# A change to a kernel

A Trainium2 kernel in raw Bass. Each change is traced through the code before it is run; then its result is given, and at the end why.

## The inputs

From the reference program:

~~~python
kernel_name = 'mk_flamingo_gated_d1_seqx_r4_1186a5'
~~~

The reference program's inputs, by name, type and shape:

~~~text
x: float32 [32, 256, 256]
ctx_2048: float32 [32, 77, 512]
g_xattn: float32 [1]
g_ffn: float32 [1]
L0_xattn_Wq: float32 [256, 1024]
L0_xattn_Wkv: float32 [512, 2048]
L0_xattn_null_kv: float32 [2, 64]
L0_xattn_Wout: float32 [1024, 256]
L0_xattn_ln_scale: float32 [256]
L0_xattn_ln_bias: float32 [256]
L0_ffn_Wr: float32 [256, 32]
L0_ffn_br: float32 [32]
L0_ffn_Wg_s: float32 [256, 128]
L0_ffn_bg_s: float32 [128]
L0_ffn_Wu_s: float32 [256, 128]
L0_ffn_bu_s: float32 [128]
L0_ffn_Wd_s: float32 [128, 256]
L0_ffn_bd_s: float32 [256]
L0_ffn_Wg: float32 [32, 256, 128]
L0_ffn_bg: float32 [32, 128]
L0_ffn_Wu: float32 [32, 256, 128]
L0_ffn_bu: float32 [32, 128]
L0_ffn_Wd: float32 [32, 128, 256]
L0_ffn_bd: float32 [32, 256]
~~~

## The kernel

This version passes the check below. Parts that the changes do not touch are left out, as marked.

~~~python
from contextlib import ExitStack
import concourse.bass as bass
from concourse import mybir
F32 = mybir.dt.float32
F32R = mybir.dt.float32r
I32 = mybir.dt.int32
U32 = mybir.dt.uint32
ACT = mybir.ActivationFunctionType
ALU = mybir.AluOpType
AX = mybir.AxisListType
P = 128
B, N, D = 32, 256, 256
M, CTX = 77, 512
J = M + 1
HEADS, DH = 16, 64
INNER = HEADS * DH
PAIRS = HEADS // 2
HP = PAIRS // 2
TT = N // P
DC, CC = D // P, CTX // P
T = B * N
# ... lines 22 to 24 left out
I = 128
# ... lines 26 to 28 left out
PAGE = 512
PQ = PAGE // P
PAGES = T * TOPK // PAGE + ROUTED
ROW = D + ROUTED
FILLS = PAGES // 4
DENSE = T // PAGE
# ... lines 35 to 44 left out
CRING = ["K00", "K01", "C4"] + [f"K0{i}" for i in range(2, PAIRS)] + [f"K1{i}" for i in range(PAIRS)] + [
    "V00", "V01", "V10", "V11", "C0", "V20", "V21", "C1", "V30", "V31", "C2", "V40", "V41", "C3"]
CBANK = 8
PIECE, STAGES = 1024, 4
COLS = PIECE // CC
CTURN = -(-len(CRING) // CBANK) * CBANK
# ... lines 51 to 62 stand in the diff
               "Q3": ["slot"], "PV1a": ["key"], "PV1b": ["weight"]}
ROUTE = ["biased", "logits", "top", "without_top", "mask", "divisor", "affinity", "picked", "total", "placed", "next_end",
         "total_safe", "opened", "over", "page", "total_inv", "moved", "owner", "page_shift", "over_shift", "cursor", "grown",
         "slot", "scaled_inv", "key", "page_end", "top_key", "weight", "kept"]
def runs(name, b):
    if name[0] == "-":
        return False
    if name in ("N2", "L", "R"):
# ... lines 71 to 76 left out
def nth(names, name, b):
    return (b + 1) * len(names) + (names.index(name) + 1)
# ... lines 79 to 82 left out
def routed(name, b):
    return (b - 2) * len(ROUTE) + ROUTE.index(name) + 1
# ... lines 85 to 95 left out
def context_phase(nc, ctx, dram, wq, wo):
    def sb(name, shape, dt=F32):
        return ctx.enter_context(nc.sbuf_tensor(name, shape, dt))
    def sem(name):
        return ctx.enter_context(nc.semaphore(name))
    ident = sb("ident0", [P, P])
    wkv = [sb(f"wkv_{s}", [P, CC, 2 * INNER], F32R) for s in "hl"]
    stage = [sb(f"stage{i}", [P, PIECE]) for i in range(STAGES)]
    rows = sb("ctx_rows", [P, CTILES, CTX])
    ctxT = [sb(f"ctxT_{s}", [P, CC, CROWS], F32R) for s in "hl"]
    keys = [[sb(f"keys{i}_{s}", [P, CBATCHES, KPART, 2 * J], F32R) for s in "hl"] for i in range(KSLOTS)]
    null_k = sb("null_k", [P, 1])
    values = [sb(f"values{i}", [P, 2, INNER], F32R) for i in range(VSLOTS)]
# ... lines 109 to 141 left out
    def value_rows(unit):
        g, t = divmod(unit, CTILES)
        first, parts = t * P, []
# ... lines 145 to 152 left out
    with nc.Block() as block:
        @block.sync
        def _(sp):
# ... lines 156 to 168 left out
            with nc.allow_non_contiguous_dma(reason="one column of 64 elements"):
                for half, _ in halves:
                    sp.dma_start(null_k[half, :], dram["null_kv"][0:1, :].rearrange("a d -> d a")).then_inc(null_loaded, 16)
            def step(g):
                for name in CRING:
                    if not made_in(name, g):
                        continue
                    if name[0] == "K" and int(name[2]) % KPART == KPART - 1:
                        i, unit = int(name[1]), key_unit(name, g)
                        first = int(name[2]) // KPART * KPART * 2 * J
# ... lines 179 to 202 left out
            for i in range(KSLOTS):
                sp.wait_ge(keys_stored[i], 32 * len(range(i, CGROUPS * CBLOCKS * (PAIRS // KPART), KSLOTS)))
        @block.gpsimd
        def _(pool):
            pool.memset(ident[:, :], 0.0).then_inc(made, 1)
# ... lines 208 to 215 left out
        def _(act):
# ... lines 217 to 221 left out
            def step(g):
                for name in CRING:
# ... lines 224 to 227 left out
                    ps = bank(name)
                    if name[0] == "K":
                        pair, unit = int(name[2]), key_unit(name, g)
# ... lines 231 to 235 left out
                    elif name[0] == "V":
                        t, half, unit = int(name[1]), int(name[2]), value_unit(name, g)
# ... lines 238 to 264 left out
        def _(dve):
            skip, signal = counted(CRING, lo)
            def split_low(i):
                _, dst, factor = pieces[i]
                dve.wait_ge(w_hi, i + 1)
                dve.scalar_tensor_tensor(out=dst[1], in0=staged(i), scalar=factor, in1=dst[0].bitcast(F32),
                                         op0=ALU.mult, op1=ALU.subtract).then_inc(w_lo, 1)
            def step(g):
                for name in CRING:
# ... lines 274 to 276 left out
                    ps = bank(name)
# ... lines 278 to 288 left out
                    else:
                        t, half = int(name[1]), int(name[2])
# ... lines 291 to 310 left out
        def _(pe):
# ... lines 312 to 323 left out
            def step(g):
                for name in CRING:
# ... lines 326 to 329 left out
                    ps, i = bank(name), int(name[1])
# ... lines 331 to 336 left out
                    elif name[0] == "K":
# ... lines 338 to 341 left out
                        col = int(name[2]) * P
# ... lines 343 to 345 left out
                    else:
                        if name == "V00" and g == 0:
                            pe.wait_ge(w_lo, 2 * CC)
                        col = INNER + int(name[2]) * 512
                        for c in range(CC):
                            last = split_product(pe, ps[0:size(i), :], [t[:, c, i * P:i * P + size(i)] for t in ctxT],
                                                 [w[:, c, col:col + 512] for w in wkv], c == 0, c == CC - 1)
# ... lines 353 to 359 left out
def attention_phase(nc, ctx, dram, wq, wo, opened_by, rows, kept_index, ahead):
    def sb(name, shape, dt=F32):
        return ctx.enter_context(nc.sbuf_tensor(name, shape, dt))
    def sem(name):
        return ctx.enter_context(nc.semaphore(name))
    ident = sb("ident", [P, P])
# ... lines 366 to 369 left out
    null_v = sb("null_v", [1, DH])
    null_rows = sb("null_rows", [1, 2, HEADS, DH], F32R)
    x_in = sb("x_in", [P, TT, D])
    x_res = sb("x_res", [P, TT, D])
# ... lines 374 to 385 stand in the diff
    stats = [sb(f"stats{i}", [P, TT, 6]) for i in range(3)]
    mean_var = [sb(f"mean_var{i}", [P, TT, 2]) for i in range(3)]
    minus_half = sb("minus_half", [P, TT])
# ... lines 389 to 395 left out
    x2T = [sb(f"x2T_{s}", [P, DC, N], F32R) for s in "hl"]
# ... lines 397 to 402 left out
    shared_row_split = [sb(f"shared_row_{s}", [1, D], F32R) for s in "hl"]
    before = sb("before", [P, P], F32R)
# ... lines 405 to 428 left out
    over = sb("over", [P, TT, ROUTED])
    over_shift = sb("over_shift", [P, TT, ROUTED])
    slot = sb("slot", [P, TT, ROUTED])
# ... lines 432 to 438 stand in the diff
    null_loaded, null_hi, null_lo, null_stored = sem("null_v_loaded"), sem("null_v_hi"), sem("null_v_lo"), sem("null_v_stored")
    gate_ready, rows_ready = sem("gate_ready"), sem("rows_ready")
    x_loaded, res_loaded = sem("x_loaded"), sem("res_loaded")
    keys_loaded = sem("keys_loaded")
    values_loaded = [sem(f"values_loaded{i}") for i in range(2)]
# ... lines 444 to 451 left out
    ring_full, ring_hi, ring_lo = sem("ring_full"), sem("ring_hi"), sem("ring_lo")
    sim_full, max_done, exp_done = sem("sim_full"), sem("max_done"), sem("exp_done")
    inv_done, probs_ready = sem("inv_done"), sem("probs_ready")
    stats_done, aggregated, var_done, eps_done, rstd_done, shift_done, applied = (
        [sem(f"{n}{i}") for i in range(3)] for n in ("stats_done", "aggregated", "var_done", "eps_done", "rstd_done", "shift_done", "applied"))
    biased, scaled, summed = sem("biased"), sem("scaled"), sem("summed")
    x_tiles = dram["x"].rearrange("b (t p) d -> b p t d", p=P)
# ... lines 459 to 468 stand in the diff
        return ring[RING.index(name) % NBANK]
    def scores(u):
        return sim[u % 2][:, :, 0:4 * J].rearrange("p a (h j) -> p a h j", j=J)
    def destination(name):
        ps = bank(name)
# ... lines 474 to 484 stand in the diff
        q = HP * int(name[2]) + 2 * "ab".index(name[3])
        return by_two, [t[:, q:q + 2, :] for t in outT]
    with nc.Block() as block:
        @block.sync
        def _(sp):
            def load_keys(batch):
                for part, name in zip(kT, ("keys_h", "keys_l")):
# ... lines 492 to 507 stand in the diff
                if b == 0:
                    sp.wait_ge(blank_made, 1)
                else:
                    sp.wait_ge(filled[i], 16 * b)
                pages = fills_by(b) - fills_by(b - 1)
                first = (FLIGHT * fills_by(b - 1) + i * pages) * PAGE
                sp.dma_start(dram["pages"][first:first + pages * PAGE, :].rearrange("(a p q) f -> p a q f", p=P, q=PQ),
                             blank[:, :, :].unsqueeze(1).broadcast_to([P, pages, PQ, ROW])).then_inc(filled[i], 16)
# ... lines 516 to 518 left out
            sp.dma_start(gate[:, 0:1], dram["g_xattn"].unsqueeze(0).broadcast_to([P, 1])).then_inc(const_loaded, 16)
            sp.dma_start(scale_row[:, :], dram["ln_scale"].unsqueeze(0).broadcast_to([P, D])).then_inc(const_loaded, 16)
            sp.dma_start(bias_row[:, :], dram["ln_bias"].unsqueeze(0).broadcast_to([P, D])).then_inc(const_loaded, 16)
            sp.dma_start(router[:, :, :], dram["Wr"].rearrange("(c p) e -> p c e", p=P)).then_inc(const_loaded, 16)
            sp.dma_start(router_bias[:, :], dram["br"].unsqueeze(0).broadcast_to([P, ROUTED])).then_inc(const_loaded, 16)
            sp.dma_start(gate2[:, 0:1], dram["g_ffn"].unsqueeze(0).broadcast_to([P, 1])).then_inc(const_loaded, 16)
            def load_ahead():
# ... lines 526 to 530 left out
                sp.dma_start(shared_row[:, :], dram["bd_s"].unsqueeze(0)).then_inc(ahead_loaded, 16)
                with nc.allow_non_contiguous_dma(reason="two columns of 128 elements"):
                    for i, name in enumerate(("bg_s", "bu_s")):
                        sp.dma_start(ahead["shared_bias"][:, i:i + 1], dram[name].unsqueeze(1)).then_inc(ahead_loaded, 16)
            def step(b, par, h):
# ... lines 536 to 545 left out
                if -1 <= b <= B - 2:
                    if b == -1:
                        sp.wait_ge(null_lo, 1)
                        sp.dma_start(dram["values"][:, M, :].unsqueeze(0),
                                     null_rows[:, :, :, :].rearrange("p s h d -> p (s h d)").bitcast(F32).unsqueeze(1)
                                     .broadcast_to([1, B, 2 * INNER])).then_inc(null_stored, 16)
                        sp.wait_ge(null_stored, 16)
                        sp.wait_ge(zeroed, 1)
                    elif b >= 1:
                        sp.wait_ge(ring_full, nth(RING, "PV1b", b - 1))
                    load_values(b + 1)
                fill_pages(b, 1)
                if 0 <= b <= B - 2:
                    sp.wait_ge(sim_full, UNITS * (b + 1))
                    load_keys(b + 1)
                if 2 <= b <= B + 1:
                    sp.wait_ge(ring_lo, nth(EVICTED, "N2", b))
                    for cols, part in zip(x2_cols, x2T):
                        sp.dma_start(cols[:, :, (b - 2) * N:(b - 1) * N], part[:, :, :].bitcast(F32)).then_inc(x2_stored, 16)
                fill_pages(b, 2)
                if 1 <= b <= B:
                    sp.wait_ge(summed, b)
                    sp.dma_start(x1_tiles[b - 1], x1[1 - par][:, :, :]).then_inc(x1_stored[1 - par], 16)
# ... lines 569 to 583 left out
            for i, part in enumerate(shared_row_split):
                sp.dma_start(ahead["bias_stack"][3 * ROUTED + i:3 * ROUTED + i + 1, :].bitcast(F32), part[:, :].bitcast(F32)).then_inc(stack_placed, 16)
# ... lines 586 to 588 left out
        def _(pool):
            pool.memset(ident[:, :], 0.0).then_inc(made, 1)
            pool.wait_ge(made, 1)
            pool.affine_select(out=ident[:, :], in_=ident[:, :], compare_op=ALU.not_equal, fill=1.0, base=0,
                               pattern=[[-1, P]], channel_multiplier=1).then_inc(made, 1)
            pool.memset(minus_half[:, :], -0.5).then_inc(made, 1)
            for i, eps in enumerate((LN_EPS, OUT_EPS, LN_EPS)):
# ... lines 596 to 604 stand in the diff
                pool.memset(ahead["bias_stack"][:, :].bitcast(F32), 0.0).then_inc(stack_cleared, 1)
                pool.memset(triangle[:, :], 1.0).then_inc(routing_set, 1)
                pool.wait_ge(routing_set, 1)
                pool.affine_select(out=triangle[:, :], in_=triangle[:, :], compare_op=ALU.is_gt, fill=0.0, base=0,
# ... lines 609 to 616 left out
            def make_rstd(i, batch):
# ... lines 618 to 622 left out
                pool.tensor_tensor(shift[i][:, :], minus_mean[i][:, :], rstd[i][:, :], ALU.mult).then_inc(shift_done[i], 1)
# ... lines 624 to 629 left out
            def step(b, par, h):
                scatters = 3 <= b <= B
                if 1 <= b <= B:
# ... lines 633 to 635 left out
                    if b >= 3:
                        pool.wait_ge(x1_stored[1 - par], 16 * (h - 1 + par))
# ... lines 638 to 649 left out
                if 1 <= b <= B:
                    pool.wait_ge(applied[1], b)
                    pool.tensor_tensor(z[:, :, :], z[:, :, :], scale_row[:, :].unsqueeze(1).broadcast_to([P, TT, D]),
                                       ALU.mult).then_inc(scaled, 1)
                    pool.wait_ge(scaled, b)
                    pool.tensor_tensor(x1[1 - par][:, :, :], x1[1 - par][:, :, :], z[:, :, :], ALU.add).then_inc(summed, 1)
# ... lines 656 to 669 left out
        def _(act):
# ... lines 671 to 676 left out
            def exp(u, b):
                act.wait_ge(max_done, UNITS * b + u + 1)
                if UNITS * b + u >= 2:
                    act.wait_ge(probs_ready, UNITS * b + u - 1)
# ... lines 681 to 684 left out
            def high(name, b):
                if not runs(name, b):
                    return skip()
                act.wait_ge(ring_full, nth(RING, name, b))
# ... lines 689 to 697 left out
            def step(b, par, h):
                here = 0 <= b <= B - 1
                if b == -2:
                    act.wait_ge(null_loaded, 16)
                    act.activation(null_rows[:, 0, :, :], null_v[:, :].unsqueeze(1).broadcast_to([1, HEADS, DH]), ACT.Copy).then_inc(null_hi, 1)
# ... lines 703 to 710 left out
                if -1 <= b <= B - 2:
                    if b >= 0:
                        act.wait_ge(ring_full, nth(RING, "X", b - 1))
                    apply(0, xn, lambda t: x_in[:, t, :], b + 1)
                if 2 <= b <= B + 1:
                    if b - 2 >= BUFFERS:
                        act.wait_ge(scattered[(b - 2) % BUFFERS], 16 * TT * TOPK * ((b - 2) // BUFFERS))
                    apply(2, buffer(b - 2)[:, :, 0:D], lambda t: x1[par][:, t, :], b - 2)
                if here:
                    exp(0, b)
                    exp(1, b)
                if b < -1:
                    return
                for name in EVICTED:
# ... lines 725 to 731 stand in the diff
                        if b >= 2:
                            act.wait_ge(summed, b - 1)
                        apply(1, z, lambda t: bank("Ob")[:, t * D:(t + 1) * D], b - 1)
                    if name == "Q1" and 2 <= b <= B + 1:
# ... lines 736 to 739 left out
        def _(dve):
            skip, signal = counted(EVICTED, ring_lo)
            def prepare():
                dve.wait_ge(gate_ready, 2)
                for row in (scale_row, bias_row):
                    dve.tensor_scalar(row[:, :], row[:, :], gate[:, 1:2], None, ALU.mult).then_inc(rows_ready, 1)
                dve.wait_ge(router_hi, 1)
                dve.tensor_tensor(router_w[:, :, 1, :], router[:, :, :], router_w[:, :, 0, :].bitcast(F32), ALU.subtract).then_inc(router_lo, 1)
            def maximum(u, b):
                dve.wait_ge(sim_full, UNITS * b + u + 1)
                dve.tensor_reduce(minus_max[u][:, :].rearrange("p (a h) -> p a h", a=2), scores(u), AX.X,
                                  ALU.max, negate=True).then_inc(max_done, 1)
            def normalise(u, b):
                n = UNITS * b + u
                dve.wait_ge(exp_done, n + 1)
                dve.reciprocal(row_inv[u][:, :], row_sum[u][:, :]).then_inc(inv_done, 1)
# ... lines 756 to 767 stand in the diff
                for t in range(TT):
                    last = dve.bn_stats(stats[i][:, t, :], src(t))
                last.then_inc(stats_done[i], 1)
                dve.wait_ge(stats_done[i], batch + 1)
# ... lines 772 to 775 left out
                dve.tensor_scalar(minus_mean[i][:, :], mean_var[i][:, :, 0], -1.0, None, ALU.mult).then_inc(var_done[i], 1)
            def each_tile(row):
                return row[:, :].unsqueeze(1).broadcast_to([P, TT, ROUTED])
            def made_by(step, b):
                dve.wait_ge(route_made, routed(step, b))
            def route(gap, b, par, h):
                if gap == "L":
                    dve.wait_ge(ring_full, nth(RING, "L", b))
                    if b >= 3:
                        dve.wait_ge(exp_logits_done, b - 2)
                    parts = bank("L")[:, 0:2 * TT * ROUTED].rearrange("p (t a e) -> p a t e", t=TT, a=2)
                    dve.tensor_tensor(logits[:, :, :], parts[:, 0], router_bias[:, :].unsqueeze(1).broadcast_to([P, TT, ROUTED]),
# ... lines 788 to 802 left out
                elif gap == "affinity":
# ... lines 804 to 808 left out
                    dve.tensor_tensor(picked[:, :, :], affinity[:, :, :], mask[:, :, :].bitcast(F32), ALU.mult).then_inc(route_made, 1)
                elif gap == "placed":
                    made_by("picked", b)
                    dve.tensor_reduce(total[:, :], picked[:, :, :], AX.X, ALU.add).then_inc(route_made, 1)
                    if b == 2:
                        dve.wait_ge(routing_set, 8)
                    dve.wait_ge(ring_full, nth(RING, "R", b))
                    dve.tensor_tensor(placed[:, :, :], bank("R")[:, 0:TT * ROUTED].rearrange("p (t e) -> p t e", t=TT),
                                      each_tile(cursor), ALU.add).then_inc(route_made, 1)
                    dve.tensor_tensor(next_end[:, :], bank("R")[:, TT * ROUTED:(TT + 1) * ROUTED], cursor[:, :],
                                      ALU.add).then_inc(route_made, 1)
# ... lines 820 to 825 left out
                elif gap == "page":
                    made_by("opened", b)
                    dve.tensor_tensor_scan(page[par][:, :], ones[:, :], opened[:, :], page[1 - par][:, ROUTED - 1:ROUTED],
                                           ALU.mult, ALU.add).then_inc(route_made, 1)
                    dve.reciprocal(total_inv[:, :], total_safe[:, :]).then_inc(route_made, 1)
                elif gap == "moved":
                    made_by("page", b)
                    dve.scalar_tensor_tensor(out=moved[:, :], in0=page[par][:, :], scalar=float(PAGE), in1=page_end[:, :],
                                             op0=ALU.mult, op1=ALU.subtract).then_inc(route_made, 1)
                    dve.scalar_tensor_tensor(out=opened_by[:, (b - 2) * ROUTED:(b - 1) * ROUTED], in0=page[par][:, :], scalar=1.0,
                                             in1=opened[:, :], op0=ALU.add, op1=ALU.mult).then_inc(route_made, 1)
                    made_by("moved", b)
                    dve.tensor_tensor(page_shift[:, :], moved[:, :], opened[:, :], ALU.mult).then_inc(route_made, 1)
                elif gap == "slot":
                    made_by("page_shift", b)
                    dve.tensor_tensor(over_shift[:, :, :], over[:, :, :], each_tile(page_shift), ALU.mult).then_inc(route_made, 1)
                    dve.tensor_tensor(cursor[:, :], next_end[:, :], page_shift[:, :], ALU.add).then_inc(route_made, 1)
                    dve.scalar_tensor_tensor(out=grown[:, :], in0=opened[:, :], scalar=float(PAGE), in1=page_shift[:, :],
                                             op0=ALU.mult, op1=ALU.add).then_inc(route_made, 1)
                    made_by("over_shift", b)
                    dve.tensor_tensor(slot[:, :, :], placed[:, :, :], over_shift[:, :, :], ALU.add).then_inc(route_made, 1)
                    dve.tensor_scalar(scaled_inv[:, :], total_inv[:, :], gate2[:, 1:2], None, ALU.mult).then_inc(route_made, 1)
                elif gap == "key":
                    made_by("slot", b)
                    dve.scalar_tensor_tensor(out=key[:, :, :], in0=slot[:, :, :], scalar=1.0, in1=mask[:, :, :].bitcast(F32),
                                             op0=ALU.add, op1=ALU.mult).then_inc(route_made, 1)
# ... lines 852 to 856 left out
                elif gap == "weight":
# ... lines 858 to 860 left out
                    dve.tensor_tensor(buffer(b - 2)[:, :, D:ROW], picked[:, :, :],
                                      scaled_inv[:, :].unsqueeze(2).broadcast_to([P, TT, ROUTED]), ALU.mult).then_inc(route_made, 1)
# ... lines 863 to 865 left out
            def low(name, b):
                if not runs(name, b):
                    return skip()
                dve.wait_ge(ring_hi, nth(EVICTED, name, b))
                src, dst = destination(name)
                signal(dve.tensor_tensor(dst[1], src, dst[0].bitcast(F32), ALU.subtract))
            def step(b, par, h):
                here, routes = 0 <= b <= B - 1, 2 <= b <= B + 1
# ... lines 874 to 879 left out
                if b == B + 1:
                    dve.wait_ge(ahead_loaded, 144)
                    down = shared[:, 2 * DC * I:EW]
                    dve.tensor_scalar(shared_row[:, :], shared_row[:, :], gate2[0:1, 1:2], None, ALU.mult)
                    dve.tensor_scalar(down, down, gate2[:, 1:2], None, ALU.mult).then_inc(shared_gated, 1)
# ... lines 885 to 892 left out
                if here:
# ... lines 894 to 897 left out
                for name in EVICTED if b >= -1 else ():
                    low(name, b)
                    if name == "X" and here:
# ... lines 901 to 907 stand in the diff
                        route("L", b, par, h)
                    if name == "T1b" and here:
                        normalise(2, b)
                    if name == "T1b" and routes:
                        route("top", b, par, h)
                    if name == "Q0" and here:
                        normalise(3, b)
                    if name in ROUTE_AFTER and routes:
                        for part in ROUTE_AFTER[name]:
                            route(part, b, par, h)
                    if name == "T3a" and 1 <= b <= B:
                        dve.wait_ge(summed, b)
                        statistics(2, lambda t: x1[1 - par][:, t, :], b - 1)
                    if name == "Q3" and b <= B - 3:
# ... lines 922 to 928 left out
        def _(pe):
            skip, signal = counted(RING, ring_full)
            def similarity(u, b):
                n = UNITS * b + u
                pe.wait_ge(ring_lo, nth(EVICTED, "Q3", b - 1))
# ... lines 934 to 936 left out
                tt, half = u % 2, u // 2
                for i in range(HP):
                    pair = half * HP + i
# ... lines 940 to 946 left out
            def free(name, b):
                i, at = RING.index(name) - NBANK, b
                while at >= -1:
                    if i < 0:
                        i, at = i + len(RING), at - 1
                    elif runs(RING[i], at):
                        held = RING[i]
                        if held[0] == "O":
                            pe.wait_ge(applied[1], at)
                        elif held == "L":
                            pe.wait_ge(route_made, routed("logits", at))
                        elif held == "R":
                            pe.wait_ge(route_made, routed("next_end", at))
                        else:
                            pe.wait_ge(ring_lo, nth(EVICTED, held, at))
# ... lines 962 to 964 left out
            def output(name, b, par, h):
                if not runs(name, b):
                    return skip()
                if name != "Ob":
                    free(name, b)
                ps = bank(name)
                if name == "X":
                    pe.wait_ge(applied[0], b + 2)
# ... lines 973 to 988 stand in the diff
                        col = (2 * int(name[1]) + i) * P
                        last = accumulate(ps[:, i * N:(i + 1) * N],
# ... lines 991 to 1003 stand in the diff
                    last = accumulate(ps[:, t * D:(t + 1) * D],
                                      [([o[:, q, t * P:(t + 1) * P] for o in outT], [w[:, q, :] for w in wo]) for q in range(PAIRS)])
                elif name == "L":
                    if b == 2:
                        pe.wait_ge(router_lo, 1)
                    pe.wait_ge(ring_lo, nth(EVICTED, "N2", b))
                    for t in range(TT):
                        out = ps[:, 2 * t * ROUTED:2 * (t + 1) * ROUTED]
# ... lines 1012 to 1017 left out
                elif name == "R":
# ... lines 1019 to 1021 left out
                    pe.matmul(ps[:, 0:ROUTED], before[:, :], mask[:, 0, :], start=True, stop=True)
                    pe.matmul(ps[:, ROUTED:2 * ROUTED], every[:, :], mask[:, 0, :], start=True, stop=False)
                    pe.matmul(ps[:, ROUTED:2 * ROUTED], before[:, :], mask[:, 1, :], start=False, stop=True)
                    pe.matmul(ps[:, 2 * ROUTED:3 * ROUTED], every[:, :], mask[:, 0, :], start=True, stop=False)
# ... lines 1026 to 1033 left out
            def step(b, par, h):
                here = 0 <= b <= B - 1
# ... lines 1036 to 1044 left out
def expert_phase(nc, ctx, dram, opened_by, rows, kept_index, ahead):
    def sb(name, shape, dt=F32):
        return ctx.enter_context(nc.sbuf_tensor(name, shape, dt))
    def sem(name):
        return ctx.enter_context(nc.semaphore(name))
    ident = sb("ident2", [P, P])
# ... lines 1051 to 1061 left out
    w_split = [[sb(f"w{i}_{s}", [P, EW], F32R) for s in "hl"] for i in range(DEPTH)]
    xT = [[sb(f"xT{i}_{s}", [P, DC, PAGE], F32R) for s in "hl"] for i in range(XT)]
# ... lines 1064 to 1066 left out
    hid = [[sb(f"hid{i}_{s}", [P, PAGE], F32R) for s in "hl"] for i in range(2)]
# ... lines 1068 to 1127 left out
    with nc.Block() as block:
        @block.sync
        def _(sp):
            def load_x2(n):
                if n >= XT:
                    sp.wait_ge(up_full, n - XT + 1)
                for cols, part in zip(x2_cols, xT[n % XT]):
                    sp.dma_start(part[:, :, :].bitcast(F32), cols[:, :, n * PAGE:(n + 1) * PAGE]).then_inc(xT_loaded[n % XT], 16)
# ... lines 1136 to 1213 left out
        def _(pool):
            pool.memset(ident[:, :], 0.0).then_inc(made, 1)
# ... lines 1216 to 1220 left out
            for par in range(2):
                for t in range(TT):
                    for k in range(TOPK):
                        at = ((B - 2 + par) * TT + t) * TOPK + k
                        pool.indirect_dma_start(dram["pages"], bass.IndirectOffsetOnAxis(ap=kept_index[:, at:at + 1].bitcast(U32), axis=0),
                                                rows[(B - 2 + par) % BUFFERS][:, t, :], None).then_inc(scattered, 16)
# ... lines 1227 to 1289 left out
        def _(dve):
# ... lines 1291 to 1302 left out
            def spread(n):
                dve.wait_ge(weights_loaded[n % DEPTH], 16 * (n // DEPTH + 1))
                w = weights[n % DEPTH]
                dve.tensor_copy(w[:, :, ROUTED:3 * ROUTED].rearrange("p q (a e) -> p q a e", a=2),
                                w[:, :, 0:ROUTED].unsqueeze(2).broadcast_to([P, PQ, 2, ROUTED])).then_inc(weights_spread, 1)
# ... lines 1308 to 1319 left out
            def weigh(turn, s):
                j = page_of(turn, s)
                dve.wait_ge(rows_loaded[s], 16 * (turn - first_turn + 1))
                dve.scalar_tensor_tensor(out=pick[:, :, :], in0=expert_no[:, :].unsqueeze(1).broadcast_to([P, PQ, ROUTED]),
                                         scalar=owner[:, bass.ds(j, 1)], in1=xin[s][:, :, D:ROW],
                                         op0=ALU.is_equal, op1=ALU.mult).then_inc(picked, 1)
                dve.wait_ge(picked, j + 1)
                dve.tensor_reduce(row_weight[s][:, :], pick[:, :, :], AX.X, ALU.add).then_inc(row_ready, 1)
# ... lines 1328 to 1345 left out
            def step(turn, s, batch=None):
# ... lines 1347 to 1366 left out
                dve.scalar_tensor_tensor(out=hidden[s % 2][:, :], in0=gu[s % 2][1][:, :], scalar=bias, in1=act_gate[s % 2][:, :],
                                         op0=ALU.add, op1=ALU.mult).then_inc(hidden_ready, 1)
# ... lines 1369 to 1378 left out
            for i in range(2):
# ... lines 1380 to 1382 left out
                dve.scalar_tensor_tensor(out=hit[:, :].rearrange("p (b e) -> p b e", b=B),
                                         in0=opened_by[:, :].rearrange("p (b e) -> p b e", b=B), scalar=page_no[:, i:i + 1],
                                         in1=expert_no[:, :].unsqueeze(1).broadcast_to([P, B, ROUTED]),
                                         op0=ALU.is_equal, op1=ALU.mult).then_inc(hit_made, 1)
                dve.wait_ge(hit_made, i + 1)
                dve.tensor_reduce(owner_sum[:, i:i + 1], hit[:, :], AX.X, ALU.add).then_inc(owner_found, 1)
            dve.wait_ge(owner_found, 2)
            dve.tensor_copy(owner_wide[:, :, :], owner_sum[:, :].unsqueeze(2).broadcast_to([P, 2, P])).then_inc(owner_spread, 1)
# ... lines 1391 to 1398 left out
        def _(pe):
# ... lines 1400 to 1418 left out
            def gate_up(turn, s):
# ... lines 1420 to 1428 left out
                for part, done in ((0, gate_full), (1, up_full)):
                    for c in range(DC):
                        col = (part * DC + c) * I
# ... lines 1432 to 1453 left out
            def step(turn, s, batch=None):
# ... lines 1455 to 1460 left out
                if turn == 0 and s == 0:
                    pe.wait_ge(owner_spread, 1)
                    pe.transpose(xps[:, 1, 0:P], owner_wide[:, 0, :], ident[:, :])
                    pe.transpose(xps[:, 1, P:PAGES], owner_wide[0:PAGES - P, 1, :],
                                 ident[0:PAGES - P, 0:PAGES - P]).then_inc(owner_full, 1)
# ... lines 1466 to 1471 left out
        def sb(name, shape, dt=F32):
            return across.enter_context(nc.sbuf_tensor(name, shape, dt))
# ... lines 1474 to 1480 left out
            wq = [weights.enter_context(nc.sbuf_tensor(f"wq_{s}", [P, DC, INNER], F32R)) for s in "hl"]
            wo = [weights.enter_context(nc.sbuf_tensor(f"wo_{s}", [P, PAIRS, D], F32R)) for s in "hl"]
# ... lines 1483 to 1491 left out
def kernel(**inputs):
# ... lines 1493 to 1496 left out
    arrays, dram = {}, {}
# ... lines 1498 to 1500 left out
    columns = [np.asarray(inputs[f"L0_ffn_{n}"])[:, :, None] for n in ("bg", "bu")]
    arrays["in_experts"] = np.ascontiguousarray(np.concatenate(by_row + [np.asarray(inputs["L0_ffn_Wd"])] + columns, axis=2))
    for name, array in arrays.items():
        dram[name[3:]] = nc.dram_tensor(name, array.shape, F32, kind="ExternalInput").ap()
    dram["out"] = nc.dram_tensor("out_dram", (B, N, D), F32, kind="ExternalOutput").ap()
    dram["x1"] = nc.dram_tensor("x1_dram", (T, D), F32, kind="Internal").ap()
    for part in "hl":
        dram[f"keys_{part}"] = nc.dram_tensor(f"keys_{part}_dram", (B, P, PAIRS * 2 * J), F32, kind="Internal").ap()
        dram[f"x2T_{part}"] = nc.dram_tensor(f"x2T_{part}_dram", (DC, P, T), F32, kind="Internal").ap()
    dram["values"] = nc.dram_tensor("values_dram", (B, J, 2 * INNER), F32, kind="Internal").ap()
    dram["weights"] = nc.dram_tensor("weights_dram", (T, ROUTED), F32, kind="Internal").ap()
    dram["pages"] = nc.dram_tensor("pages_dram", (PAGES * PAGE, ROW), F32, kind="Internal").ap()
    dram["dense"] = nc.dram_tensor("dense_dram", (T, D), F32, kind="Internal").ap()
    dram["results"] = nc.dram_tensor("results_dram", (PAGES * PAGE, D), F32, kind="Internal").ap()
    layer(nc, dram)
    return run_bass_kernel_spmd(nc, [arrays], core_ids=[0]).results[0]["out_dram"]
~~~

## The check

Each version is built for the chip and then run in the instruction-level simulator with its race detector on. The run must end, and the outputs must be finite and agree with the reference within bounds. A version can fail by a data race, a semaphore race, a deadlock, NaN or inf, wrong values, a read of memory that it has not written, or a refusal by the build. The simulator fills memory that was never written with NaN and refuses most reads of bytes that still belong to an earlier tile.

## Change 1, to the kernel above

~~~diff
--- before.py
+++ after.py
@@ -51,12 +51,11 @@
 KPART = 2
 KSLOTS = 3
 VSLOTS = 2
-RING = ["X", "N2", "Oa", "T0a", "T1a", "T1b", "Ob", "L", "Q0", "Q1", "-0", "PV0a", "PV0b", "R", "T2a", "T3a",
-        "Q2", "T3b", "Q3", "-1", "PV1a", "PV1b", "-2", "-3"]
+RING = ["X", "N2", "Oa", "T0a", "T0b", "T1a", "Ob", "T1b", "L", "Q0", "-0", "Q1", "PV0a", "PV0b", "R", "T2a",
+        "T2b", "T3a", "Q2", "T3b", "Q3", "PV1a", "PV1b", "-1"]
 NBANK = 4
 EVICTED = [n for n in RING if n[0] not in "OLR-"]
 UNITS = 2 * TT
-REST = J - DH
 BUFFERS = 3
 FLIGHT = 4
 ROUTE_AFTER = {"Q1": ["mask"], "PV0a": ["affinity"], "PV0b": ["placed"], "T3a": ["opened"], "T3b": ["page", "moved"],
@@ -374,12 +373,11 @@
     xn = sb("xn", [P, TT, D])
     xnT = [sb(f"xnT_{s}", [P, DC, N], F32R) for s in "hl"]
     kT = [sb(f"kT_{s}", [P, PAIRS, 2 * J], F32R) for s in "hl"]
-    v_main = [sb(f"v_main{i}", [P, 2, PAIRS, P], F32R) for i in range(2)]
-    v_rest = [sb(f"v_rest{i}", [P, 2, 2, HP, P], F32R) for i in range(2)]
+    values = [sb(f"v{i}", [P, 2, HEADS, P], F32R) for i in range(2)]
     qT = [sb(f"qT_{s}", [P, PAIRS, N], F32R) for s in "hl"]
     outT = [sb(f"outT_{s}", [P, PAIRS, N], F32R) for s in "hl"]
     exps = [sb(f"exps{i}", [P, PAIRS, J]) for i in range(2)]
-    probs = [sb(f"probs{i}", [P, PAIRS * J]) for i in range(2)]
+    probs = [sb(f"probs{i}", [P, PAIRS, J]) for i in range(2)]
     minus_max = [sb(f"minus_max{u}", [P, PAIRS]) for u in range(UNITS)]
     row_sum = [sb(f"row_sum{u}", [P, PAIRS]) for u in range(UNITS)]
     row_inv = [sb(f"row_inv{u}", [P, PAIRS]) for u in range(UNITS)]
@@ -432,7 +430,7 @@
     key = sb("key", [P, TT, ROUTED])
     top_key = sb("top_key", [P, TT, TOPK])
     grown = sb("grown", [P, ROUTED])
-    pT = [sb(f"pT_{s}", [P, HP + 1, N], F32R) for s in "hl"]
+    pT = [sb(f"pT_{s}", [P, PAIRS, N], F32R) for s in "hl"]
     sim = [ctx.enter_context(nc.psum_tensor(f"sim{i}", [P, 2, 512], F32)) for i in range(2)]
     ring = [ctx.enter_context(nc.psum_tensor(f"ring{i}", [P, 512], F32)) for i in range(NBANK)]
     const_loaded, zeroed, made = sem("const_loaded"), sem("zeroed"), sem("made")
@@ -459,10 +457,8 @@
     x1_tiles = dram["x1"].rearrange("(b t p) d -> b p t d", t=TT, p=P)
     x2_cols = [dram[f"x2T_{s}"].rearrange("c p n -> p c n") for s in "hl"]
     weight_tiles = dram["weights"].rearrange("(b t p) e -> b p t e", t=TT, p=P)
-    def main_values(batch, part, pair):
-        return v_main[batch % 2][:, part, pair, :]
-    def rest_values(batch, part, half, pair):
-        return v_rest[batch % 2][0:PAIRS * REST, part, half, pair, :]
+    def head_values(batch, head):
+        return [values[batch % 2][0:J, part, head, :] for part in range(2)]
     def buffer(batch):
         return rows[batch % BUFFERS]
     def bank(name):
@@ -474,11 +470,9 @@
         by_two = ps[:, :].rearrange("p (c n) -> p c n", c=2)
         if name in ("X", "N2"):
             return by_two, [t[:, :, :] for t in (xnT if name == "X" else x2T)]
-        if name in ("T1b", "T3b"):
-            return ps[0:PAIRS * REST, 0:N], [t[0:PAIRS * REST, HP, :] for t in pT]
         if name[0] == "T":
-            tt = int(name[1]) % 2
-            return ps[:, :].rearrange("p (h n) -> p h n", h=4), [t[:, 0:HP, tt * P:(tt + 1) * P] for t in pT]
+            tt, first = int(name[1]) % 2, 4 * "ab".index(name[2])
+            return ps[0:J, :].rearrange("p (h n) -> p h n", h=4), [t[0:J, first:first + 4, tt * P:(tt + 1) * P] for t in pT]
         if name[0] == "Q":
             q = 2 * int(name[1])
             return by_two, [t[:, q:q + 2, :] for t in qT]
@@ -492,16 +486,9 @@
                     sp.dma_start(part[:, :, :].rearrange("p q j -> p (q j)").bitcast(F32), dram[name][batch]).then_inc(keys_loaded, 16)
             def load_values(batch):
                 by_pair = dram["values"][batch].rearrange("m (a s d) -> m a s d", s=2, d=DH)
-                by_head = dram["values"][batch].rearrange("m (a h d) -> m a h d", h=PAIRS, d=DH)
-                main = v_main[batch % 2][:, :, :, :].rearrange("p s q d -> p (s q) d")
-                rest = v_rest[batch % 2][:, :, :, :, :].rearrange("p s f q d -> p (s f) q d")
+                v = values[batch % 2][:, :, :, :].rearrange("p a (q s) d -> p (a q) s d", s=2)
                 for s in range(2):
-                    sp.dma_start(main[s * DH:(s + 1) * DH, :, s * DH:(s + 1) * DH].bitcast(F32),
-                                 by_pair[0:DH, :, s, :]).then_inc(values_loaded[batch % 2], 16)
-                for head in range(PAIRS):
-                    col = head % 2 * DH
-                    sp.dma_start(rest[head * REST:(head + 1) * REST, :, head // 2, col:col + DH].bitcast(F32),
-                                 by_head[DH:J, :, head, :]).then_inc(values_loaded[batch % 2], 16)
+                    sp.dma_start(v[0:J, :, s, s * DH:(s + 1) * DH].bitcast(F32), by_pair[:, :, s, :]).then_inc(values_loaded[batch % 2], 16)
             def fill_pages(b, i):
                 if not 0 <= b <= B - 1:
                     return
@@ -596,9 +583,8 @@
                 pool.memset(eps_col[i][:, :], eps).then_inc(made, 1)
             pool.wait_ge(made, 6)
             def prepare():
-                for t in (*(v[:, :, :, :].rearrange("p s q d -> p (s q d)") for v in v_main),
-                          *(v[:, :, :, :, :].rearrange("p s f q d -> p (s f q d)") for v in v_rest)):
-                    last = pool.memset(t.bitcast(F32), 0.0)
+                for v in values:
+                    last = pool.memset(v[:, :, :, :].rearrange("p s h d -> p (s h d)").bitcast(F32), 0.0)
                 last.then_inc(zeroed, 1)
                 pool.memset(blank[:, :, :], 0.0).then_inc(blank_made, 1)
             def prepare_routing():
@@ -725,7 +711,7 @@
                     high(name, b)
                     if name == "N2" and here:
                         exp(2, b)
-                    if name == "T1b" and here:
+                    if name == "T1a" and here:
                         exp(3, b)
                     if name == "Q0" and 1 <= b <= B:
                         act.wait_ge(ring_full, nth(RING, "Ob", b))
@@ -756,12 +742,9 @@
                 dve.wait_ge(inv_done, n + 1)
                 if n >= 2:
                     before_b, before_u = divmod(n - 2, UNITS)
-                    dve.wait_ge(ring_full, nth(RING, "T1b" if before_u < 2 else "T3b", before_b))
-                e, inv = exps[u % 2], row_inv[u][:, :].unsqueeze(2)
-                main = probs[u % 2][:, 0:PAIRS * DH].rearrange("p (h j) -> p h j", j=DH)
-                rest = probs[u % 2][:, PAIRS * DH:PAIRS * J].rearrange("p (h j) -> p h j", j=REST)
-                dve.tensor_tensor(main, e[:, :, 0:DH], inv.broadcast_to([P, PAIRS, DH]), ALU.mult)
-                dve.tensor_tensor(rest, e[:, :, DH:J], inv.broadcast_to([P, PAIRS, REST]), ALU.mult).then_inc(probs_ready, 1)
+                    dve.wait_ge(ring_full, nth(RING, f"T{before_u}b", before_b))
+                dve.tensor_tensor(probs[u % 2][:, :, :], exps[u % 2][:, :, :], row_inv[u][:, :].unsqueeze(2).broadcast_to([P, PAIRS, J]),
+                                  ALU.mult).then_inc(probs_ready, 1)
             def statistics(i, src, batch):
                 if batch:
                     dve.wait_ge(applied[i], batch)
@@ -901,7 +884,7 @@
                         maximum(2, b)
                     if name == "N2" and here:
                         maximum(3, b)
-                    if name == "T1b" and 1 <= b <= B:
+                    if name == "T1a" and 1 <= b <= B:
                         dve.wait_ge(ring_full, nth(RING, "Ob", b))
                         statistics(1, lambda t: bank("Ob")[:, t * D:(t + 1) * D], b - 1)
                     if name == "T1b" and routes:
@@ -973,16 +956,11 @@
                     for c in range(DC):
                         for t in range(TT):
                             last = pe.transpose(ps[:, c * N + t * P:c * N + (t + 1) * P], xn[:, t, c * P:(c + 1) * P], ident[:, :])
-                elif name in ("T1b", "T3b"):
-                    first = int(name[1]) - 1
-                    pe.wait_ge(probs_ready, UNITS * b + first + 2)
-                    for tt in range(TT):
-                        last = pe.transpose(ps[0:PAIRS * REST, tt * P:(tt + 1) * P], probs[tt][:, PAIRS * DH:PAIRS * J], ident[:, :])
                 elif name[0] == "T":
-                    u = int(name[1])
+                    u, first = int(name[1]), 4 * "ab".index(name[2])
                     pe.wait_ge(probs_ready, UNITS * b + u + 1)
-                    for i in range(HP):
-                        last = pe.transpose(ps[:, i * P:(i + 1) * P], probs[u % 2][:, i * P:(i + 1) * P], ident[:, :])
+                    for i in range(4):
+                        last = pe.transpose(ps[0:J, i * P:(i + 1) * P], probs[u % 2][:, first + i, :], ident[:, :])
                 elif name[0] == "Q":
                     pe.wait_ge(ring_lo, nth(EVICTED, "X", b))
                     for i in range(2):
@@ -991,13 +969,13 @@
                                           [([w[:, c, col:col + P] for w in wq], [t[:, c, :] for t in xnT]) for c in range(DC)])
                 elif name[0] == "P":
                     half = int(name[2])
-                    pe.wait_ge(values_loaded[par], 16 * (2 + PAIRS) * (h + 1))
-                    pe.wait_ge(ring_lo, nth(EVICTED, f"T{2 * half + 1}b", b))
+                    pe.wait_ge(values_loaded[par], 32 * (h + 1))
+                    pe.wait_ge(ring_lo, nth(EVICTED, f"T{2 * half + 1}{name[3]}", b))
                     for i in range(2):
                         pair = 2 * "ab".index(name[3]) + i
                         last = accumulate(ps[:, i * N:(i + 1) * N],
-                                          [([main_values(b, part, HP * half + pair) for part in range(2)], [t[:, pair, :] for t in pT]),
-                                           ([rest_values(b, part, half, pair) for part in range(2)], [t[0:PAIRS * REST, HP, :] for t in pT])])
+                                          [(head_values(b, half * PAIRS + head), [t[0:J, head, :] for t in pT])
+                                           for head in (2 * pair, 2 * pair + 1)])
                 elif name[0] == "O":
                     pe.wait_ge(ring_lo, nth(EVICTED, "PV1b", b - 1))
                     t = "ab".index(name[1])
~~~

### Trace

1. Hunks in order.
 - `RING` is reordered: T0b and T2b appear, and pads -2 and -3 go. Banks and `nth` values shift; `REST` goes.
 - `v_main`/`v_rest` become `values` [P,2,16,128] twice. `probs` becomes 3-D, and `pT` grows from 5 to 8 slices.
 - `head_values` replaces two helpers. `destination` for T names uses J=78 partitions and four heads.
 - `load_values` becomes two DMAs per batch. `prepare` clears two tensors.
 - `exp(3)` and `statistics(1)` move from after T1b to after T1a.
 - `normalise` makes one multiply and waits on `T{before_u}b`.
 - The PE T branch is unified. PV waits on 32*(h+1) and on T1/T3 with its own letter.

2. Ring indices: X0 N2 1 Oa2 T0a3 T0b4 T1a5 Ob6 T1b7 L8 Q0 9 -0 10 Q1 11 PV0a12 PV0b13 R14 T2a15 T2b16 T3a17 Q2 18 T3b19 Q3 20 PV1a21 PV1b22 -1 23. The length is 24, a multiple of 4, so banks repeat each step. `Ob` calls no `free`, so it must share Oa's bank: 2%4 = 6%4 = 2. That holds, and 3, 4, 5 between them use banks 3, 0, 1.

3. Who frees each slot, in the middle trip? Walking `free` back by four:
 - X waits Q3 of b-1, N2 waits PV1a, Oa waits PV1b, and T0a skips the pad and waits T3b.
 - T0b waits X, T1a waits N2, T1b waits T0a, L waits T0b, Q0 waits T1a, Q1 waits T1b.
 - PV0a waits L through `routed("logits")`, and PV0b waits Q0. R skips -0 and waits `applied[1]` for Ob.
 - T2a waits Q1, T2b waits PV0a, T3a waits PV0b, and Q2 waits R through `next_end`.
 - T3b waits T2a, Q3 waits T2b, PV1a waits T3a, PV1b waits Q2.
 Every holder is found by name, so no bank is overwritten while read. First trips, where `runs` is false, walk further back as before.

4. Can those waits cycle with the DVE and ACT orders? DVE does low(X), maximum(2), low(N2), maximum(3), then T0a, T0b, T1a. After T1a it waits for Ob; PE issues Ob at index 6, before T1b, and Ob needs no later eviction. Then low(T1b) needs PE's T1b, which needs T0a's low: already done. Route L waits for L, which needs N2 and T0b lows: done. normalise(2) waits T0b full: done. After Q0, normalise(3) waits T1b full: done.

5. Had `statistics(1)` stayed after T1b it would also have been safe. At T1a the Ob wait is reachable because Ob depends on PV1b of b-1. PE's T1b comes after Ob and waits on T0a's low, which DVE finished earlier. There is no cycle.

6. ACT: exp(3) after T1a waits `max_done` 4b+4, given by DVE after N2, and `probs_ready` 4b+2, from units 0 and 1. Neither needs T1b. At Q0 it waits Ob, index 6, issued. R needs `applied[1]` from that point and the mask after Q1. `placed` then waits R, and PE's Q2 waits `next_end`, made in `placed`, before DVE's low(T2a). PE's T2a, T2b, T3a need Q1, PV0a, PV0b lows. It progresses.

7. Where does PE issue similarity(3)? The lines are left out. maximum(3) precedes low(T0a), and PE's T1b now needs low(T0a). A call placed after T1b would therefore cycle; one placed after X, N2, Oa, a T before T1b, or Ob would not. The printed lines show no such placement, so this stays a residual risk, not a fault.

8. `probs` reuse: T0b is PE's last read of `probs[0]` for unit 0, T1b of `probs[1]`. For n=4b+2 the wait is T0b of b; for n=4b+4, `divmod` gives (b,2), T2b of b; for n=4b+5, T3b. Each matches the new `u % 2` reads, and the "a" transposes come earlier on PE, whose matmuls complete in program order according to the Trainium skill's TensorE page.

9. `pT` reuse: T2a overwrites slices 0:4, columns 0:128, which PV0a read. ACT writes after `ring_full` reaches T2a, index 15, beyond PV0b at 13. The same holds for T3a, T2b, T3b, and for T0a of b+1 against PV1b of b. Low halves follow high ones, so no write outruns a read.

10. `pT` production: PV0a reads heads 0 to 3, both column halves. Those are T0a and T1a, and the wait is T1a's low. PV0b reads 4 to 7 and waits T1b, after T0b. PV1a and PV1b wait T3a and T3b likewise. Rows 78 to 127 are never written and never read, since operands use `0:J`.

11. Is the values layout right? `values` strides per partition are part 2048, head 128; with q and s split, part 2048 = 8 × 256, so `(a q)` merges into 16. `v[0:J,:,s,s*64:...]` is [78,16,64], and `by_pair[:,:,s,:]` is [78,16,64] too. Pair q with side s gives head 2q+s, columns s*64. PV uses `half*8 + 2*pair + s`, which is pair half*4+pair, the former `HP*half+pair`. The other 64 columns are zero from the memset, so the two accumulated heads fill opposite output halves.

12. Contraction: row 77, the null value, is included in rows 0..77; it is stored under `null_stored` before the first load. K is 78, M 128, N 256 (1 KiB of a bank), from partition 0, SBUF inputs into PSUM. Two column groups in a bank run one after the other, so the second start clears bits of a finished group only.

13. Transposes: probs[:, head, :] is [128,78] against ident [128,128], output [78,128] at i*128, four filling 512 columns. `destination` reads ps[0:78] as 4×128 against pT[0:78, 4, 128]: shapes agree, and every byte read was written. The DVE multiply has both operands [P,8,78] with the inverse broadcast, one SBUF write.

14. Load counts: two DMAs × 16 = 32 per batch on that parity's semaphore, and PV waits 32*(h+1). For h=0 that is 32, for h=15 it is 512. The next load of the same parity waits `ring_full` PV1b of b-1, after PV consumed the prior 32, so increments of two batches cannot mix. The first loads follow `zeroed`, incremented by the last memset; each Q7 core takes its own share in order, as the Trainium skill says of GPSIMD.

15. Space: values 2×16384 = 32768 bytes, against 2×8192 + 2×8192 = 32768. `probs` is unchanged at 2496 each. `pT` gains 3×256×4×2 = 6144 bytes. The full total cannot be formed, because several tensors are in left-out lines. The printed large ones come to about 175 KiB with `wq`, `wo` and `rows`, under the 208 KiB usable. PSUM stays at 4+4 banks.

16. Leftover names: no printed line still uses `REST`, `v_main`, `v_rest` or `main_values`. Sbuf names `v0`, `v1` meet no printed twin. The hidden part of `runs` decides T0b and T2b; `destination` and the PE T branch judge them by first letter.

17. Weighing: no printed line yields a fault. The riskiest new access is the ACT write of T2a into `pT` slices PV0 reads, closed by `act.wait_ge(ring_full, nth(RING, name, b))`. Residual doubts are the hidden similarity placement (deadlock) and 6 KiB more SBUF. The version is expected to pass.

Verdict before the run: it passes the check (chance of passing: 86 in 100).

### Result

The version passed the check. It also gave the right result on a Trainium2 chip.

## Why change 1 passed

A near version failed with a data race:

~~~text
PsumBankConflict: PSUM bank conflict (core 0): PE WRITE(ring3) and the earlier PE WRITE(ring3) both use PSUM bank 7, partitions 0-31, and nothing orders them: the earlier instruction is PE instruction #1472 and engine PE is only synchronized with PE instructions through #1442. PSUM collision: two Tensor Engine matmuls from different row tiles (stationary operands at SBUF partitions 0 and 32, tiling mode 32x128) write the same PSUM bank quadrant (partitions 0-127 and 0-127) without ordering. The PE array runs different row tiles of one tiling mode concurrently; on trn2 this is NRT error 1004 (PSUM_COLLISION) at 4 or more fp32 columns per matmul and silently wrong sums at 1-2 columns.
[cut]
~~~

From that version to this one (the hunks that bear on the fault; 10 others are left out):

~~~diff
--- before.py
+++ after.py
@@ -460,8 +458,6 @@
     x2_cols = [dram[f"x2T_{s}"].rearrange("c p n -> p c n") for s in "hl"]
     weight_tiles = dram["weights"].rearrange("(b t p) e -> b p t e", t=TT, p=P)
-    def main_values(batch, part, pair):
-        return v_main[batch % 2][:, part, pair, :]
-    def rest_values(batch, part, half, pair):
-        return v_rest[batch % 2][32*pair:32*pair+32, part, half, pair, :]
+    def head_values(batch, head):
+        return [values[batch % 2][0:J, part, head, :] for part in range(2)]
     def buffer(batch):
         return rows[batch % BUFFERS]
@@ -992,11 +970,11 @@
                 elif name[0] == "P":
                     half = int(name[2])
-                    pe.wait_ge(values_loaded[par], 16 * (2 + PAIRS) * (h + 1))
-                    pe.wait_ge(ring_lo, nth(EVICTED, f"T{2 * half + 1}b", b))
+                    pe.wait_ge(values_loaded[par], 32 * (h + 1))
+                    pe.wait_ge(ring_lo, nth(EVICTED, f"T{2 * half + 1}{name[3]}", b))
                     for i in range(2):
                         pair = 2 * "ab".index(name[3]) + i
                         last = accumulate(ps[:, i * N:(i + 1) * N],
-                                          [([main_values(b, part, HP * half + pair) for part in range(2)], [t[:, pair, :] for t in pT]),
-                                           ([rest_values(b, part, half, pair) for part in range(2)], [t[32*pair:32*pair+32, HP, :] for t in pT])])
+                                          [(head_values(b, half * PAIRS + head), [t[0:J, head, :] for t in pT])
+                                           for head in (2 * pair, 2 * pair + 1)])
                 elif name[0] == "O":
                     pe.wait_ge(ring_lo, nth(EVICTED, "PV1b", b - 1))
~~~

The place most easily broken is the PV accumulation. Each PV name writes two column groups of one ring bank, over all 128 partitions. The deciding line is `return [values[batch % 2][0:J, part, head, :] for part in range(2)]`, with the moving side `t[0:J, head, :]`. Every stationary operand starts at partition 0 and spans 78 rows, more than a 32- or 64-row tile, so no two PV matmuls lie in different row tiles.

The near version took the leftover rows as `v_rest[batch % 2][32*pair:32*pair+32, part, half, pair, :]`. Its message names stationary operands at partitions 0 and 32, mode 32x128, both writing ring3. The likely pair is PV0a's: it has pairs 0 and 1, and if the near version keeps the `RING` of the kernel before the change (its own is not printed), index 11 gives 11 % 4 = 3. `start` and `stop` order nothing between row tiles.

The rule comes from the message and from the Trainium skill's PSUM page: different row tiles may not write one bank quadrant at once, and software must keep them apart. The kernel before the change was protected by `[0:PAIRS * REST, ...]`, 112 rows from partition 0.

The trace in hindsight. Step 12 comes nearest: "K is 78 ... from partition 0". It never draws the row-tile conclusion, and step 17 ranks the `pT` reuse as the riskiest access instead. The bank walk in step 3 recounts correctly, as do 32 and 512 in step 14 and 32768 and 6144 bytes in step 15.

Step 15's "about 175 KiB" rests on left-out shapes. `wq`, `wo`, `x_in`, `x_res`, `xn`, `xnT`, `kT`, `values`, `qT`, `outT`, `exps`, `probs`, `pT` and `x2T` total 148992 bytes, 145.5 KiB; the shape of `rows` is not printed. Step 7 (placement of `similarity`) and step 16 (`runs`) also rested on left-out lines. The pass settles both, and the space doubt.

To carry over. When a change re-slices matmul operands along partitions, list each stationary operand's start partition and row count for every matmul writing one PSUM bank quadrant. Different row tiles of one tiling mode there need explicit ordering, even within one accumulation.
